# A change to a kernel

A Trainium2 kernel in raw Bass. Each change is traced through the code before it is run; then its result is given, and at the end why.

## The inputs

From the reference program:

~~~python
kernel_name = 'mk_vit_tower_d1_tok_img512_r4_c966cf'
~~~

The reference program's inputs, by name, type and shape:

~~~text
x: float32 [64, 3, 224, 224]
L0_tok_W: float32 [128, 2352]
L0_tok_b: float32 [128]
L0_tok_class_token: float32 [1, 128]
L0_tok_pos_embed: float32 [65, 128]
L0_attn_Wq: float32 [128, 128]
L0_attn_bq: float32 [128]
L0_attn_Wk: float32 [128, 128]
L0_attn_bk: float32 [128]
L0_attn_Wv: float32 [128, 128]
L0_attn_bv: float32 [128]
L0_attn_Wo: float32 [128, 128]
L0_attn_bo: float32 [128]
L0_ffn_ln_scale: float32 [128]
L0_ffn_ln_bias: float32 [128]
L0_ffn_shared_in_w: float32 [512, 128]
L0_ffn_shared_out_w: float32 [128, 256]
L0_ffn_shared_out_b: float32 [128]
L0_ffn_expert_in_w: float32 [512, 128]
L0_ffn_expert_out_weight: float32 [8, 128, 256]
L0_ffn_expert_out_bias: float32 [8, 128]
L0_ffn_group_gate_w: float32 [2, 128]
L0_ffn_expert_gate_w: float32 [8, 128]
L0_ffn_group_bias: float32 [2]
L0_ffn_expert_bias: float32 [8]
~~~

## The kernel

This version passes the check below. Parts that the changes do not touch are left out, as marked.

~~~python
from contextlib import ExitStack
import numpy as np
import concourse.bass as bass
from concourse import mybir
F32 = mybir.dt.float32
F32R = mybir.dt.float32r
ALU = mybir.AluOpType
ACT = mybir.ActivationFunctionType
AX = mybir.AxisListType
IMAGES, CHANNELS, SIDE, GRID = 64, 3, 224, 8
PATCH = SIDE // GRID
NPATCH = GRID * GRID
SEQ = NPATCH + 1
# ... lines 14 to 18 left out
GROUPS = IMAGES // GROUP_IMAGES
TOK = GROUP_IMAGES * NPATCH
TILES = TOK // 128
HEADS, DH = 8, 16
HP = HEADS // 2
# ... lines 24 to 59 left out
def need(engine, event, g, k=None):
    value = event.per * g + (event.per if k is None else k)
    if isinstance(value, int) and value <= 0:
        return
    engine.wait_ge(event.sem, value)
def vit_tower(nc, A, out):
    ctx = ExitStack()
    with ctx:
        def sb(name, shape, dt=F32):
            return ctx.enter_context(nc.sbuf_tensor(name, shape, dt))
        def ps(name, shape):
            return ctx.enter_context(nc.psum_tensor(name, shape, F32))
# ... lines 72 to 113 left out
        k_bd = sb("k_bd", [128, GROUP_IMAGES, HP, SEQ])
        v_bd = sb("v_bd", [128, IMAGES // 2, 2, HP, 32])
        shift = [sb(f"shift{i}", [128, HP, 2, SEQ]) for i in range(2)]
        probs = [sb(f"probs{i}", [128, HP, 2 * NPATCH]) for i in range(2)]
        exp_cls = sb("exp_cls", [128, TILES, HP, 2])
        patch_sum = sb("patch_sum", [128, TILES, HP, 2])
        row_max = [sb(f"row_max{i}", [128, 2, 2 * 2]) for i in range(2)]
        row_sum = sb("row_sum", [128, TILES, HP, 2])
        row_rec = sb("row_rec", [128, TILES, HP, 2])
        probs_t = [sb(f"probs_t{i}", [128, 512]) for i in range(2)]
        attn_patch = [sb(f"attn_patch{i}", [128, 8, 2, DH]) for i in range(2)]
        p_cls = [sb(f"p_cls{i}", [128, 2, HP, 2]) for i in range(2)]
        attn_cls = [sb(f"attn_cls{i}", [128, 2, HP, 2, DH]) for i in range(2)]
        attn_nat = sb("attn_nat", [128, TILES, HP, 2, DH])
# ... lines 128 to 159 left out
        routed = sb("routed", [128, TILES, D])
        y_out = sb("y_out", [128, TOK])
        free = [b[:, i * D:(i + 1) * D] for b in (hidden[:, 0], hidden[:, 1], y_out, routed.rearrange("p t d -> p (t d)"))
                for i in range(4)]
        (bk_row, bo_row, cls_row, pos0_row, h_cls, hn_cls, hn_cls_t, q_cls_raw, q_cls, k_cls_raw, k_cls, qn_cls, v_cls,
         cc_mul) = free[:14]
        w_in_raw, w_eout_raw = silu, prod
        cls_stats = sb("cls_stats", [128, 6])
        cls_mv = sb("cls_mv", [128, 2])
        cls_var = sb("cls_var", [128, 1])
        cls_rstd = sb("cls_rstd", [128, 1])
        k_cls_sum = sb("k_cls_sum", [128, 3 * HEADS])
        k_cls_t = sb("k_cls_t", [128, 1])
        qn_cls_t = sb("qn_cls_t", [128, 1])
        v_cls_hp = sb("v_cls_hp", [128, HP, DH])
        bo2 = sb("bo2", [128, D])
        cc_row = sb("cc_row", [128, HEADS])
        cc_pick = sb("cc_pick", [128, HEADS])
        cc_col = sb("cc_col", [128, 1])
        v_cls_rows = sb("v_cls_rows", [128, D])
        h_cls_bo = sb("h_cls_bo", [128, D])
        tc_max0 = sb("tc_max0", [128, 4])
        tc_max = sb("tc_max", [128, 4])
        tc_shift = x_main[:, 8, 0:4 * NPATCH].rearrange("p (a m) -> p a m", m=NPATCH)
        tc_exp = x_main[:, 9, 0:4 * NPATCH].rearrange("p (a m) -> p a m", m=NPATCH)
        tc_cc = sb("tc_cc", [128, 4])
        tc_cc_exp = sb("tc_cc_exp", [128, 4])
        tc_sum = sb("tc_sum", [128, 3, 4])
        tc_prob = x_main[:, 10, 0:4 * NPATCH].rearrange("p (a m) -> p a m", m=NPATCH)
        tc_pcc = sb("tc_pcc", [128, 4])
        tc_pcc_bd = sb("tc_pcc_bd", [128, 2, 16, 2])
        tc_prob_t = sb("tc_prob_t", [128, 256])
        tc_own = x_main[:, 11, :].rearrange("p (b a h) -> p b a h", b=2, h=HEADS)
        tc_own_sum = sb("tc_own_sum", [128, 2, IMAGES // 2])
        table_row = sb("table_row", [128, 1])
        y_cls, routed_cls = x_main[:, 12, 0:D], x_main[:, 12, D:2 * D].rearrange("p (t d) -> p t d", d=D)
        tc_attn_t = x_main[:, 13, 0:IMAGES]
        acc = ps("acc", [128, 512])
        scores = ps("scores", [128, 2, 512])
# ... lines 199 to 206 stand in the diff
        x_used = ev("x_used", len(PIECES))
        xthi_done, xtlo_done, wt_done = ev("xthi_done"), ev("xtlo_done"), ev("wt_done", 0)
        stored = ev("stored", 32)
        acc_full, hT_done = ev("acc_full"), ev("hT_done")
        nat_full, nat_done = ev("nat_full"), ev("nat_done")
        bn1_done, mv1_step = ev("bn1_done", TILES), ev("mv1_step", 6)
        var1_done, rstd1_done = ev("var1_done"), ev("rstd1_done")
        hn_done, hnt_full, hnt_done = ev("hn_done", TILES), ev("hnt_full"), ev("hnt_done")
        k_full, kt_done, kbd_done = ev("k_full"), ev("kt_done"), ev("kbd_done", HP)
        q_full, qraw_done, ks_full = ev("q_full"), ev("qraw_done"), ev("ks_full")
        ks_step, cscore_done, qn_done = ev("ks_step", 2), ev("cscore_done"), ev("qn_done")
        qt_full, q_done = ev("qt_full"), ev("q_done", 2)
        v_full, v_done = ev("v_full"), ev("v_done", 2)
        s_full, max_done, sub_done = ev("s_full", TILES), ev("max_done", TILES), ev("sub_done", TILES)
        exp_done, psum_done = ev("exp_done", 2 * TILES), ev("psum_done", TILES)
        sum_done, rec_done = ev("sum_done", 2), ev("rec_done", 2)
        pt_full, pt_done, pv_full = ev("pt_full", TILES), ev("pt_done", TILES), ev("pv_full", TILES)
        pcls_done, acls_done = ev("pcls_done", 2), ev("acls_done", 4)
        o1_done, attn_done = ev("o1_done", 4), ev("attn_done", 8)
        ot_full, ot_done, y_full = ev("ot_full"), ev("ot_done"), ev("y_full")
        hbo_done, h2_done = ev("hbo_done"), ev("h2_done")
        bn2_done, mv2_step = ev("bn2_done", TILES), ev("mv2_step", 6)
        var2_done, rstd2_done = ev("var2_done"), ev("rstd2_done")
        z_done, zt_full, zt_done = ev("z_done", TILES), ev("zt_full"), ev("zt_done", 2)
        zlo_done = ev("zlo_done")
        hhi_done, hlo_done = ev("hhi_done", HC), ev("hlo_done", HC)
        whi_done, wlo_done = ev("whi_done", 0), ev("wlo_done", 0)
        g_full, shift_done, rexp_done = ev("g_full"), ev("shift_done"), ev("rexp_done")
        route_step, comb_done, count_done = ev("route_step", 17), ev("comb_done"), ev("count_done", 2)
        cnt_full, cnt_done = ev("cnt_full"), ev("cnt_done")
        ina_full, inb_full = ev("ina_full", 4), ev("inb_full", 4)
        silu_done, hid_done = ev("silu_done", 4), ev("hid_done", 4)
        sht_full, sht_done = ev("sht_full"), ev("sht_done")
        sh_full, ysh_done = ev("sh_full"), ev("ysh_done")
        e_full, prod_done = ev("e_full", 2 * TILES), ev("prod_done", 2 * TILES)
        tree1_done, tree2_done, tree_done = ev("tree1_done", TILES), ev("tree2_done", TILES), ev("tree_done", TILES)
        yout_done = ev("yout_done")
        table_done = ev("table_done", 2)
        pool_init = ev("pool_init", 0)
        hcls_step, cpow_step = ev("hcls_step", 0), ev("cpow_step", 0)
        cpe, cact, cdve = ev("cpe", 0), ev("cact", 0), ev("cdve", 0)
        tpe, tact, tdve = ev("tpe", 0), ev("tact", 0), ev("tdve", 0)
        POOL_INIT = 4
        first_loads = [(w_patch_tail[:, :], A["w_patch_tail"]), (const[:, :], A["const"])]
        row_loads = [(hidden[:, 0, :], A["rows"].to_broadcast([128, 4 * D])), (w_attn[:, :, :], A["w_attn"]),
                     (bq_row[:, :], A["bq_row"].to_broadcast([128, D]))]
        ffn_loads = [(w_in_raw[0][:, :], A["w_in"][:, 0]), (w_in_raw[1][:, :], A["w_in"][:, 1]),
                     (w_eout_raw[0][:, :, :], A["w_eout"][:, 0].rearrange("p (a e) d -> p a (e d)", e=EG)),
                     (w_eout_raw[1][:, :, :], A["w_eout"][:, 1].rearrange("p (a e) d -> p a (e d)", e=EG)),
                     (w_gate[:, :], A["w_gate"]), (gate_b[:, :], A["gate_b"].to_broadcast([128, NGATE])),
                     (w_sout[:, :, :], A["w_sout"]), (out_bias[:, :], A["out_bias"])]
        FIRST, ROW, FFN = 16 * len(first_loads), 16 * len(row_loads), 16 * len(ffn_loads)
        def groups(body):
            for g in range(GROUPS):
                body(g, g % 2)
        def has_next(g):
            return not (isinstance(g, int) and g == GROUPS - 1)
        def has_last(g):
            return not (isinstance(g, int) and g == 0)
        def has_patch(g):
            return g < GROUPS - 1
        def tail_ahead(g):
            return {1: 3, 2: 4, 3: 5, 4: 6, 6: 7}.get(g)
# ... lines 270 to 275 stand in the diff
            return isinstance(g, int) and g == GROUPS
        def ffn_banks(g, k):
            if is_class(g):
                bank = (O, acc)[k % 2]
                return bank[:, 0:64], bank[:, 64:128]
            even = (B0, B1) if g == GROUPS - 1 else (C0, C1)
            return even if k % 2 == 0 else (scores[:, 0, :], scores[:, 1, :])
        def is_int(g, value):
            return isinstance(g, int) and g == value
        def z_bank(g):
            return C0 if is_int(g, 0) else B1
        def gate_bank(g):
            return B0 if is_class(g) else C1
        def count_bank(g):
            return B0[:, 128:256] if is_class(g) else B1
        def shared_bank(g):
            return B0[:, 384:512] if is_class(g) else C0
        def shared_t_bank(g):
            return B0[:, 256:384] if is_class(g) else C0
        ysh_t = hn_t
        def expert_bank(u):
            return (C1, scores[:, 0, :], scores[:, 1, :], C0)[u % 4]
        block = ctx.enter_context(nc.Block())
        @block.sync
        def _(sp):
            def load_x(g):
                if isinstance(g, int) and g == 0:
                    load_tail(0)
                for i, (a, b) in enumerate(PIECES):
                    need(sp, x_used, g - 1, i + 1)
                    src = A["x_main"][bass.ds(g, 1), :, a:b, :].rearrange("g p j t -> (g p) j t")
                    sp.dma_start(x_main[:, a:b, :], src).then_inc(x_in[i].sem, 16)
                if not (isinstance(g, int) and g == 0):
                    load_tail(g)
            def load_tail(g):
                need(sp, xtlo_done, g - 1)
                src = A["x_tail"][bass.ds(g, 1), :, :].rearrange("g p t -> (g p) t")
                sp.dma_start(x_tail[:, :], src).then_inc(x_in[-1].sem, 16)
            def store(g):
                need(sp, yout_done, g)
                for b2 in range(2):
                    sp.dma_start(out_rows(g, b2), y_out[64 * b2:64 * b2 + 64, :].rearrange("n (t d) -> n t d", d=D))\
                        .then_inc(stored.sem, 16)
            load_x(0)
            for dst, src in ffn_loads:
                sp.dma_start(dst, src).then_inc(w_ffn.sem, 16)
            load_x(1)
            load_x(2)
            load_x(3)
            load_x(4)
            with sp.Fori(5, GROUPS) as g:
                store(g - 5)
                load_x(g)
            for g in range(GROUPS - 5, GROUPS):
                store(g)
            need(sp, yout_done, GROUPS)
            sp.dma_start(out[:, 0, :], y_cls[0:IMAGES, 0:D]).then_inc(stored.sem, 16)
            sp.wait_ge(stored.sem, 32 * GROUPS + 16)
        @block.tensor
        def _(pe):
            mm = nc.tensor.matmul
            def transposes(dst, tiles, rows=128):
                for t, src in enumerate(tiles):
                    last = nc.tensor.transpose(dst[0:rows, t * 128:(t + 1) * 128], src, ident)
                return last
            def patch(g, j0, j1):
                if j0 == 0:
                    need(pe, hT_done, g - 1)
                for j in range(j0, j1):
                    for i, (a, _) in enumerate(PIECES):
                        if j == a:
                            need(pe, x_in[i], g)
                            if isinstance(g, int) and g == 0:
                                pe.wait_ge(w_piece[i].sem, 16)
                    if j < NMAIN:
                        last = mm(acc[:, :], w_patch[:, j, :], x_main[:, j, :], start=(j == 0), stop=False)
                        if any(j == b - 1 for _, b in PIECES):
                            last.then_inc(x_used.sem, 1)
                    else:
                        need(pe, xtlo_done, g)
                        mm(acc[:, :], w_tail[:, :], x_tail_hi[:, :], start=False, stop=False)
                        mm(acc[:, :], w_tail[:, :], x_tail_lo[:, :], start=False, stop=True)\
# ... lines 358 to 365 stand in the diff
                need(pe, ot_done, g - 1)
                transposes(B1, [hn_nat[:, t * 128:(t + 1) * 128] for t in range(TILES)]).then_inc(hnt_full.sem, 1)
            def k_proj(g):
                need(pe, hnt_done, g)
                if not is_int(g, 1):
                    need(pe, zt_done, g - 1)
                mm(B1[:, :], wk[:, :], hn_t[:, :], start=True, stop=True).then_inc(k_full.sem, 1)
            def q_proj(g):
                need(pe, h2_done, g - 1)
                for t in range(TILES):
                    last = mm(B0[:, t * D:(t + 1) * D], hn_t[:, t * 128:(t + 1) * 128], wq[:, :], start=True, stop=True)
                last.then_inc(q_full.sem, 1)
            def k_sums(g):
                need(pe, kt_done, g)
                need(pe, o1_done, g - 1)
                for t in range(TILES):
                    last = mm(O[:, t * 16:(t + 1) * 16], k_t[:, t * 128:(t + 1) * 128], k_sel[:, :], start=True, stop=True)
                last.then_inc(ks_full.sem, 1)
            def v_proj(g):
                need(pe, qraw_done, g)
                for t in range(TILES):
                    last = mm(B0[:, t * D:(t + 1) * D], hn_t[:, t * 128:(t + 1) * 128], wv[:, :], start=True, stop=True)
                last.then_inc(v_full.sem, 1)
            def q_transpose(g):
                need(pe, qn_done, g)
                need(pe, kbd_done, g)
                transposes(B1, [q_nat[:, t * 128:(t + 1) * 128] for t in range(TILES)]).then_inc(qt_full.sem, 1)
            def score(g, p):
                if p == 0:
                    need(pe, q_done, g)
# ... lines 396 to 407 stand in the diff
            def prob_transpose(g, p):
                need(pe, exp_done, g, 2 * p + 2)
                dst = prob_bank(p)
                if p == 0:
                    need(pe, v_done, g)
                elif p == 1:
                    need(pe, q_done, g)
                else:
                    need(pe, pt_done, g, (1, 3)[p - 2])
                transposes(dst, [probs[p % 2][:, hp, :] for hp in range(HP)]).then_inc(pt_full.sem, 1)
            def prob_v(g, p):
                need(pe, pt_done, g, p + 1)
                if p == 0:
                    need(pe, v_done, g)
                    need(pe, cscore_done, g)
                elif p == 2:
                    need(pe, o1_done, g, 2)
                for hp in range(HP):
                    c = (p % 2) * 256 + hp * 64
                    pair = v_bd[:, bass.ds(g * TILES + p, 1), :, hp, :].rearrange("p a b c -> p (a b) c")
                    last = mm(O[:, c:c + 64].rearrange("p (b c) -> p b c", b=2), probs_t[p % 2][:, hp * 128:(hp + 1) * 128], pair,
                              start=True, stop=True)
                last.then_inc(pv_full.sem, 1)
            def attn_transpose(g):
                need(pe, attn_done, g)
                need(pe, pt_done, g, 2)
                if has_last(g):
                    need(pe, cnt_done, g - 1)
                transposes(B1, [attn_nat[:, t].rearrange("p h e d -> p (h e d)") for t in range(TILES)])\
                    .then_inc(ot_full.sem, 1)
            def out_proj(g):
                need(pe, ot_done, g)
                need(pe, pt_done, g)
                for t in range(TILES):
                    last = mm(B0[:, t * D:(t + 1) * D], attn_t[:, t * 128:(t + 1) * 128], wo[:, :],
                              start=True, stop=True)
                last.then_inc(y_full.sem, 1)
            def z_transpose(g):
                need(pe, z_done, g)
                if has_next(g):
# ... lines 448 to 457 left out
            def ffn_in(g, k, n):
# ... lines 459 to 462 left out
                elif is_int(g, GROUPS - 1) and k < 2:
# ... lines 464 to 466 left out
                elif k == 0:
                    need(pe, route_step, g, 2)
                    need(pe, prod_done, g - 1)
                elif k == 1:
                    need(pe, sub_done, g)
                else:
                    need(pe, hid_done, g, k - 1)
                need(pe, zlo_done, g)
                for bank, first, full in ((a_bank, c * 128, ina_full), (b_bank, H + c * 128, inb_full)):
                    cols = slice(first, first + 128)
                    mm(bank[:, 0:n], w_in_hi[:, net, cols], z_hi[:, 0:n], start=True, stop=False)
                    mm(bank[:, 0:n], w_in_hi[:, net, cols], z_lo[:, 0:n], start=False, stop=False)
                    mm(bank[:, 0:n], w_in_lo[:, net, cols], z_hi[:, 0:n], start=False, stop=True)\
                        .then_inc(full.sem, 1)
            def counts(g, tiles, rows):
                need(pe, count_done, g)
                if isinstance(g, int) and g == GROUPS - 1:
                    need(pe, hid_done, g, 3)
                elif not is_class(g):
                    need(pe, pt_done, g + 1, 2)
                else:
                    need(pe, route_step, g, 2)
                for t in range(tiles):
                    last = nc.tensor.transpose(count_bank(g)[0:BIAS_ROWS, t * 128:t * 128 + rows], count[0:rows, t, :],
                                               ident[0:rows, 0:rows])
                last.then_inc(cnt_full.sem, 1)
            def shared_t(g, n, parts=(0, 1)):
                dst = shared_t_bank(g)[:, 0:n]
                if 0 in parts:
                    need(pe, hid_done, g)
                    if is_class(g):
                        need(pe, cnt_done, g)
                    elif is_int(g, GROUPS - 1):
                        need(pe, prod_done, g - 1)
                    mm(dst, w_sout[:, 0, :], hidden[:, 0, 0:n], start=True, stop=False)
                if 1 in parts:
                    need(pe, cnt_done, g)
                    mm(dst, w_sout[:, 1, :], hidden[:, 1, 0:n], start=False, stop=False)
                    mm(dst, bias_s[:, :], count_t[:, 0:n], start=False, stop=True).then_inc(sht_full.sem, 1)
            def shared_natural(g, tiles, rows):
                need(pe, sht_done, g)
                for t in range(tiles):
                    last = nc.tensor.transpose(shared_bank(g)[0:rows, t * D:(t + 1) * D], ysh_t[:, t * 128:t * 128 + rows],
                                               ident)
                last.then_inc(sh_full.sem, 1)
            def expert(g, u, rows):
                t, half = u // 2, u % 2
                if u == 0:
                    need(pe, hlo_done, g)
                    if is_int(g, GROUPS - 1):
                        need(pe, route_step, g, 2)
                    if not (isinstance(g, int) and g >= GROUPS - 2):
                        need(pe, nat_done, g + 2)
                elif u == 1 and not (isinstance(g, int) and g >= GROUPS - 1):
                    need(pe, sub_done, g + 1)
                elif u == 3:
                    need(pe, ysh_done, g)
                elif u >= 4:
                    need(pe, prod_done, g, u - 3)
                if isinstance(g, int) and g == GROUPS:
                    need(pe, prod_done, g - 1)
                dst = expert_bank(u)
                cols = slice(t * 128, t * 128 + rows)
                for c in range(HC):
                    w_hi, w_lo = (w[:, c, half * EG:(half + 1) * EG, :].rearrange("p e d -> p (e d)")
                                  for w in (w_eout_hi, w_eout_lo))
                    h_hi, h_lo = hidden_hi[:, c, cols], hidden_lo[:, c, cols]
                    mm(dst[0:rows, :], h_hi, w_hi, start=(c == 0), stop=False)
                    mm(dst[0:rows, :], h_hi, w_lo, start=False, stop=False)
                    last = mm(dst[0:rows, :], h_lo, w_hi, start=False, stop=(c == HC - 1))
                last.then_inc(e_full.sem, 1)
            def class_columns():
                pe.wait_ge(cdve.sem, 9)
                nc.tensor.transpose(C0[:, 0:128], k_cls[:, :], ident)
                nc.tensor.transpose(C0[:, 128:256], qn_cls[:, :], ident).then_inc(cpe.sem, 1)
            def class_scores():
                need(pe, cscore_done, GROUPS - 1)
                need(pe, hT_done, GROUPS - 1)
                for half in range(2):
                    last = nc.tensor.transpose(acc[:, half * 128:(half + 1) * 128],
                                               cls_scores[:, half * 128:(half + 1) * 128], ident)
                last.then_inc(tpe.sem, 1)
            def class_probs():
                pe.wait_ge(tdve.sem, 11)
                for half in range(2):
                    last = nc.tensor.transpose(acc[:, 256 + half * 128:256 + (half + 1) * 128],
                                               tc_prob[:, 2 * half:2 * half + 2, :].rearrange("p b m -> p (b m)"), ident)
                last.then_inc(tpe.sem, 1)
            def class_values(half):
                if half == 0:
                    pe.wait_ge(tact.sem, 3)
                    need(pe, o1_done, GROUPS - 1)
                    pe.wait_ge(cdve.sem, 20)
                for pair in range(16 * half, 16 * half + 16):
                    for b2, bank in ((0, acc), (1, O)):
                        r = slice(64 * b2, 64 * b2 + 64)
                        mm(bank[:, pair * HEADS:(pair + 1) * HEADS],
                           v_bd[r, pair, b2, :, :].rearrange("p h c -> p (h c)"),
                           tc_prob_t[r, pair * HEADS:(pair + 1) * HEADS], start=True, stop=True)
                if half:
                    mm(O[:, 256:256 + IMAGES], v_cls_rows[:, :], tc_pcc_bd[:, :, :, :].rearrange("p a b c -> p (a b c)"),
                       start=True, stop=True).then_inc(tpe.sem, 1)
            def class_out():
                pe.wait_ge(tdve.sem, 15)
                mm(acc[0:IMAGES, 128:256], tc_attn_t[:, :], wo[:, :], start=True, stop=True).then_inc(tpe.sem, 1)
            patch(0, 0, NMAIN)
            pe.wait_ge(wt_done.sem, 2)
            patch(0, NMAIN, NMAIN + 1)
            to_natural(0, 0)
            patch(1, 0, 1)
            pe.wait_ge(w_row.sem, ROW)
            pe.wait_ge(hcls_step.sem, 4)
            nc.tensor.transpose(B1[:, 0:128], hn_cls[:, :], ident).then_inc(cpe.sem, 1)
            patch(1, 1, 2)
            pe.wait_ge(cact.sem, 1)
            mm(O[:, 0:128], hn_cls_t[:, :], wq[:, :], start=True, stop=True)
            mm(O[:, 128:256], hn_cls_t[:, :], wk[:, :], start=True, stop=True)
            mm(O[:, 256:384], hn_cls_t[:, :], wv[:, :], start=True, stop=True)
            mm(O[:, 384:512], bv_col[:, 0:1].to_broadcast([128, 128]), wo[:, :], start=True, stop=True)\
                .then_inc(cpe.sem, 1)
            patch(1, 2, 4)
            normed_t(0)
            patch(1, 4, AHEAD)
            def attention_first(g, par, nxt):
                if nxt:
# ... lines 592 to 600 stand in the diff
                expert(g - 1, 0, 128)
                prob_v(g, 2)
                prob_transpose(g, 3)
                shared_t(g - 1, TOK)
                prob_v(g, 3)
                shared_natural(g - 1, TILES, 128)
# ... lines 607 to 627 stand in the diff
                    counts(g - 1, TILES, 128)
                    shared_t(g - 1, TOK, (0,))
                prob_v(g, 3)
                to_natural(g + 1, 1 - par)
                if last:
                    shared_t(g - 1, TOK, (1,))
                    expert(g - 1, 0, 128)
                    shared_natural(g - 1, TILES, 128)
            def body(g, par):
                nxt, last = has_next(g), has_last(g)
                lean = not has_patch(g)
                def fill(j0, j1):
                    if lean:
                        return
                    if last:
                        first = SHARE * (g - 1)
                        for n in range(first + j0, min(first + j1, (NMAIN + 1) * (GROUPS - 3))):
                            p, j = divmod(n, NMAIN + 1)
                            patch(3 + p, j, j + 1)
                    elif j1 <= 3:
                        patch(1, AHEAD + 8 + 2 * j0 - (j0 > 0), AHEAD + 9 + 4 * (j1 > 1))
                    else:
                        a, b = FIRST_FILL[j0], FIRST_FILL[j1]
                        patch(2, a, b)
                def fill_first(j0, j1):
                    if not last:
                        patch(2, j0, j1)
                k_proj(g)
                if not last:
                    patch(1, AHEAD, AHEAD + 2)
                if last and not is_int(g, 1):
                    gates(g - 1, TILES, 128)
                if not last:
                    class_columns()
                    patch(1, AHEAD + 2, AHEAD + 4)
                q_proj(g)
                if not last:
                    patch(1, AHEAD + 4, AHEAD + 6)
                if is_int(g, 1):
                    z_transpose(0)
                if last:
                    k_sums(g)
                v_proj(g)
                if not last:
                    pe.wait_ge(cdve.sem, 12)
                    k_sums(g)
                    patch(1, AHEAD + 6, AHEAD + 8)
                if is_int(g, 1):
                    gates(0, TILES, 128)
                    pe.wait_ge(wlo_done.sem, 6)
                if last:
                    ffn_in(g - 1, 0, TOK)
                    ffn_in(g - 1, 1, TOK)
                if not nxt:
                    class_scores()
                q_transpose(g)
                if last:
                    ffn_in(g - 1, 2, TOK)
# ... lines 686 to 692 stand in the diff
                else:
                    attention_filled(g, par, last, fill)
                fill_first(13, 15)
                attn_transpose(g)
                if last and not lean:
                    expert(g - 1, 1, 128)
                fill_first(15, 16)
                out_proj(g)
                if last and not lean:
                    expert(g - 1, 2, 128)
                fill_first(16, 18)
                if not last:
                    normed_t(g + 1)
                    fill_first(18, NMAIN + 1)
                elif nxt:
                    normed_t(g + 1)
                else:
                    class_probs()
                    class_values(0)
                    z_transpose(g)
                if last:
                    expert(g - 1, 3, 128)
                if last:
                    expert(g - 1, 4, 128)
                    expert(g - 1, 5, 128)
                if nxt and last:
                    z_transpose(g)
                elif not nxt:
                    ffn_in(g, 0, TOK)
                if last:
                    expert(g - 1, 6, 128)
                    expert(g - 1, 7, 128)
            groups(body)
            L = GROUPS - 1
            gates(L, TILES, 128)
            for k in range(1, 4):
                ffn_in(L, k, TOK)
            class_values(1)
            counts(L, TILES, 128)
            shared_t(L, TOK, (0,))
# ... lines 733 to 757 left out
        def _(act):
            def go(dst, src, func=ACT.Copy, **kw):
                return nc.scalar.activation(dst, src, func, **kw)
# ... lines 761 to 763 left out
            def natural(g, par):
                need(act, nat_full, g)
                need(act, h2_done, g - 2)
                go(h_nat[par][:, :], C1[:, :]).then_inc(nat_done.sem, 1)
# ... lines 768 to 778 left out
            def v_blocks(g):
                need(act, v_full, g)
                for b2 in range(2):
                    r = slice(64 * b2, 64 * b2 + 64)
                    go(v_bd[r, bass.ds(g * TILES, TILES), b2, :, :], B0[r, :].rearrange("p (a h c) -> p a h c", h=HP, c=32))\
                        .then_inc(v_done.sem, 1)
            def k_blocks(g):
                need(act, k_full, g)
                for hp in range(HP):
# ... lines 788 to 791 left out
            def exps(g, p):
                need(act, sub_done, g, p + 1)
# ... lines 794 to 812 left out
            def z_out(g, n):
                need(act, zt_full, g)
                need(act, inb_full, g - 1)
                for dst in (z_hi, z_t):
                    go(dst[:, 0:n], z_bank(g)[:, 0:n], ACT.Identity, scale=ln_scale[:, 0:1], bias=ln_bias[:, 0:1])\
                        .then_inc(zt_done.sem, 1)
            def hidden_high(g, c, n):
                need(act, hid_done, g, HC + c + 1)
# ... lines 821 to 826 left out
            def silus(g, k, n):
                need(act, inb_full if is_class(g) else ina_full, g, k + 1)
                if k >= 2:
                    need(act, hid_done, g, k - 1)
# ... lines 831 to 843 left out
            for dst, src in first_loads:
                act.dma_start(dst, src).then_inc(w_first.sem, 16)
            for dst, src in row_loads:
                act.dma_start(dst, src).then_inc(w_row.sem, 16)
# ... lines 848 to 862 left out
            def class_columns():
                act.wait_ge(cpe.sem, 3)
                go(k_cls_t[:, :], C0[:, 0:1]).then_inc(cact.sem, 1)
                go(qn_cls_t[:, :], C0[:, 128:129]).then_inc(cact.sem, 1)
                act.wait_ge(cact.sem, 3)
                for hp in range(HP):
                    r = slice(32 * hp, 32 * hp + 32)
                    go(k_bd[r, :, hp, NPATCH:SEQ], k_cls_t[r, 0:1].unsqueeze(2).to_broadcast([32, GROUP_IMAGES, 1]))\
# ... lines 871 to 888 left out
            def attention_filled(g, par, last):
# ... lines 890 to 897 left out
                elif tail_ahead(g):
# ... lines 899 to 966 left out
        def _(dve):
# ... lines 968 to 984 left out
                need(dve, step, g, 6)
                v.tensor_scalar(var[r, T], m[r, 5, T], scale / D, offset, ALU.mult, ALU.add).then_inc(var_done.sem, 1)
            def normalise(dst, src, mv, rstd, done, tiles, rows):
                for t in range(tiles):
                    v.tensor_scalar(dst[0:rows, t * 128:(t + 1) * 128], src[0:rows, t * 128:(t + 1) * 128],
                                    mv[0:rows, 0, t:t + 1], rstd[0:rows, t:t + 1], ALU.subtract, ALU.mult)\
                        .then_inc(done.sem, 1)
            def tokens(g, par):
                need(dve, acc_full, g)
                v.scalar_tensor_tensor(h_t[par][:, :].rearrange("p (b n) -> p b n", n=NPATCH),
                                       acc[:, :].rearrange("p (b n) -> p b n", n=NPATCH), tok_b[:, 0:1],
                                       pos_t[:, :].unsqueeze(1).to_broadcast([128, GROUP_IMAGES, NPATCH]),
                                       ALU.add, ALU.mult).then_inc(hT_done.sem, 1)
            def norm1(g, par):
                need(dve, nat_done, g)
                moments(h_nat[par], stats1, mv1, var1, 1.0, LN_EPS, bn1_done, mv1_step, var1_done, g, TILES, 128)
            def norm1_scale(g, par):
                need(dve, rstd1_done, g)
                normalise(hn_nat, h_nat[par], mv1, rstd1, hn_done, TILES, 128)
            def q_add(g):
                need(dve, q_full, g)
                need(dve, qt_full, g - 1)
                v.tensor_tensor(q_nat[:, :].rearrange("p (t d) -> p t d", d=D),
                                B0[:, :].rearrange("p (t d) -> p t d", d=D),
                                bq_row[:, :].unsqueeze(1).to_broadcast([128, TILES, D]), ALU.add)\
                    .then_inc(qraw_done.sem, 1)
            def q_norm(g):
                need(dve, ks_full, g)
                sums = O[:, 0:TILES * 16].rearrange("p (t n) -> p t n", n=16)
                v.tensor_scalar(q_sum_eps[:, :, :], sums[:, :, 0:HEADS], ATTN_EPS, None, ALU.add).then_inc(ks_step.sem, 1)
                v.tensor_copy(cls_scores[:, bass.ds(g * (TILES * HEADS), TILES * HEADS)]
                              .rearrange("p (t n) -> p t n", n=HEADS), sums[:, :, HEADS:16]).then_inc(cscore_done.sem, 1)
                need(dve, ks_step, g, 1)
                v.reciprocal(q_rec[:, :, :], q_sum_eps[:, :, :]).then_inc(ks_step.sem, 1)
                need(dve, ks_step, g, 2)
                need(dve, qraw_done, g)
                v.scalar_tensor_tensor(q_nat[:, :].rearrange("p (h d) -> p h d", d=DH),
                                       q_nat[:, :].rearrange("p (h d) -> p h d", d=DH), 0.0,
                                       bcast(q_rec[:, :, :].rearrange("p t h -> p (t h)"), DH), ALU.max, ALU.mult)\
# ... lines 1024 to 1030 stand in the diff
                v.tensor_tensor(shift[p % 2][:, :, :, :].rearrange("p (a h) b m -> p a (h b) m", a=2), s,
                                bcast(row_max[p % 2][:, :, :], SEQ), ALU.subtract)\
                    .then_inc(sub_done.sem, 1)
            def row_sums(g, p):
                need(dve, exp_done, g, 2 * p + 2)
                v.tensor_reduce(patch_sum[:, p], probs[p % 2][:, :, :].rearrange("p h (b m) -> p h b m", b=2), AX.X,
                                ALU.add).then_inc(psum_done.sem, 1)
                if p % 2:
                    half = p // 2
                    pair = slice(2 * half, 2 * half + 2)
                    need(dve, psum_done, g, p + 1)
                    v.tensor_tensor(row_sum[:, pair], patch_sum[:, pair], exp_cls[:, pair], ALU.add)\
                        .then_inc(sum_done.sem, 1)
                    need(dve, sum_done, g, half + 1)
                    need(dve, pcls_done, g - 1, half + 1)
                    v.reciprocal(row_rec[:, pair], row_sum[:, pair])\
                        .then_inc(rec_done.sem, 1)
            def attn_scale(g, half):
                need(dve, pv_full, g, 2 * half + 2)
                need(dve, rec_done, g, half + 1)
                o = O[:, :].rearrange("p (a b e d) -> p a b e d", a=8, b=2, e=2)
                for e in range(2):
                    r = slice(64 * e, 64 * e + 64)
                    rec = row_rec[r, 2 * half:2 * half + 2].rearrange("p a h b -> p (a h) b")
                    v.tensor_tensor(attn_patch[half][r], o[r, :, :, e, :], bcast(rec, DH), ALU.mult)\
                        .then_inc(o1_done.sem, 1)
            def attn_sum(g, half):
                need(dve, acls_done, g, 2 * half + 2)
                need(dve, o1_done, g, 2 * half + 2)
                if half == 0:
                    need(dve, ot_full, g - 1)
                cls = attn_cls[half][:, :, :, :, :].rearrange("p a h b d -> p (a h) b d")
                dst = attn_nat[:, 2 * half:2 * half + 2].rearrange("p a h e d -> p (a h) e d")
                for b2 in range(2):
                    for e in range(2):
                        o, r = slice(64 * b2, 64 * b2 + 64), slice(64 * e, 64 * e + 64)
                        v.tensor_tensor(dst[o, :, e, :], attn_patch[half][r, :, b2, :], cls[r, :, b2, :], ALU.add)\
                            .then_inc(attn_done.sem, 1)
            def residual(g, par):
                need(dve, y_full, g)
# ... lines 1071 to 1152 left out
            def hidden_mul(g, k, n):
# ... lines 1154 to 1156 left out
                dst = silu[c] if net else hidden[:, c]
                v.tensor_tensor(dst[:, 0:n], silu[k % 2][:, 0:n], ffn_banks(g, k)[1][:, 0:n], ALU.mult)\
                    .then_inc(hid_done.sem, 1)
            def shared_add(g, src, tiles, rows):
# ... lines 1161 to 1163 left out
                dst = y_cls if is_class(g) else y_out
                v.tensor_tensor(dst[0:rows, 0:tiles * D], shared_bank(g)[0:rows, 0:tiles * D],
# ... lines 1166 to 1273 left out
            def class_own():
                dve.wait_ge(tpe.sem, 3)
                for b2, bank in ((0, acc), (1, O)):
                    v.tensor_tensor(tc_own[:, b2], bank[:, 0:256].rearrange("p (a h) -> p a h", h=HEADS),
# ... lines 1278 to 1317 left out
            def body(g, par):
# ... lines 1319 to 1340 left out
                elif last and has_last(g - 1):
# ... lines 1342 to 1413 left out
        def _(pool):
# ... lines 1415 to 1428 left out
            def class_value(g, half):
# ... lines 1430 to 1435 left out
                for a in range(2):
                    q.tensor_tensor(attn_cls[half][:, a],
                                    p_cls[half][:, a].unsqueeze(3).to_broadcast([128, HP, 2, DH]),
                                    v_cls_hp[:, :, :].unsqueeze(2).to_broadcast([128, HP, 2, DH]), ALU.mult)\
# ... lines 1440 to 1495 left out
            def body(g, par):
# ... lines 1497 to 1507 left out
                elif tail_ahead(g):
# ... lines 1509 to 1539 left out
OUT_SHAPE = (IMAGES, SEQ, D)
# ... lines 1541 to 1588 left out
~~~

## The check

Each version is built for the chip and then run in the instruction-level simulator with its race detector on. The run must end, and the outputs must be finite and agree with the reference within bounds. A version can fail by a data race, a semaphore race, a deadlock, NaN or inf, wrong values, a read of memory that it has not written, or a refusal by the build. The simulator fills memory that was never written with NaN and refuses most reads of bytes that still belong to an earlier tile.

## Change 1, to the kernel above

~~~diff
--- before.py
+++ after.py
@@ -199,8 +199,8 @@
         B0 = ps("B0", [128, 512])
         B1 = ps("B1", [128, 512])
         O = ps("O", [128, 512])
-        C0 = ps("C0", [128, 512])
-        C1 = ps("C1", [128, 512])
+        C = ps("C", [128, 2, 512])
+        C0, C1 = C[:, 0, :], C[:, 1, :]
         w_piece = [ev(f"w_piece{i}", 0) for i in range(len(PIECES))]
         w_first, w_row, w_ffn = ev("w_first", 0), ev("w_row", 0), ev("w_ffn", 0)
         x_in = [ev(f"x_in{i}", 16) for i in range(len(PIECES) + 1)]
@@ -270,6 +270,8 @@
         def out_rows(g, b2):
             rows = out.rearrange("(g t b) n d -> g b n t d", t=TILES, b=2)
             return rows[bass.ds(g, 1), b2, 1:SEQ, :, :].rearrange("g n t d -> (g n) t d")
+        def score_banks(p):
+            return C if p % 2 else scores
         def prob_bank(p):
             return (B0, B1, B0, B0)[p]
         def is_class(g):
@@ -358,8 +360,7 @@
                             .then_inc(acc_full.sem, 1)
             def to_natural(g, par):
                 need(pe, hT_done, g)
-                if not (isinstance(g, int) and g <= 1):
-                    need(pe, hid_done, g - 2)
+                need(pe, sub_done, g - 1)
                 transposes(C1, [h_t[par][:, t * 128:(t + 1) * 128] for t in range(TILES)]).then_inc(nat_full.sem, 1)
             def normed_t(g):
                 need(pe, hn_done, g)
@@ -396,12 +397,12 @@
                     if has_last(g):
                         need(pe, hid_done, g - 1)
                 else:
-                    need(pe, sub_done, g, p)
+                    need(pe, sub_done, g, p - 1)
                 for b2 in range(2):
                     b = 2 * p + b2
                     for half in range(2):
                         r, pairs = slice(64 * half, 64 * half + 64), slice(2 * half, 2 * half + 2)
-                        dst = scores[:, half, 0:HP * SEQ].rearrange("p (h b m) -> p h b m", h=2, b=2)[:, :, b2, :]
+                        dst = score_banks(p)[:, half, 0:HP * SEQ].rearrange("p (h b m) -> p h b m", h=2, b=2)[:, :, b2, :]
                         last = mm(dst, q_mask[r, b, :, :].rearrange("p e n -> p (e n)"),
                                   k_bd[r, b, pairs, :].rearrange("p h m -> p (h m)"), start=True, stop=True)
                 last.then_inc(s_full.sem, 1)
@@ -592,9 +593,9 @@
                     to_natural(g + 1, 1 - par)
                 prob_transpose(g, 0)
                 score(g, 2)
+                score(g, 3)
                 prob_transpose(g, 1)
                 prob_v(g, 0)
-                score(g, 3)
                 prob_v(g, 1)
                 counts(g - 1, TILES, 128)
                 prob_transpose(g, 2)
@@ -607,21 +608,27 @@
                 expert(g - 1, 1, 128)
                 expert(g - 1, 2, 128)
             def attention_filled(g, par, last, fill):
-                fill(3, 5)
+                fill(*((1, 5) if last else (3, 5)))
                 prob_transpose(g, 0)
-                fill(5, 6)
-                prob_v(g, 0)
+                if not last:
+                    fill(5, 6)
+                    prob_v(g, 0)
                 score(g, 2)
-                fill(*((6, 8) if last else (6, 9)))
+                if not last:
+                    fill(6, 9)
+                score(g, 3)
+                if last:
+                    fill(5, 7)
                 prob_transpose(g, 1)
-                fill(*((8, 9) if last else (9, 10)))
+                fill(*((7, 9) if last else (9, 10)))
+                if last:
+                    prob_v(g, 0)
                 prob_v(g, 1)
-                score(g, 3)
-                fill(*((9, 11) if last else (10, 13)))
+                fill(*((9, 12) if last else (10, 13)))
                 prob_transpose(g, 2)
-                fill(*((11, 12) if last else (13, 14)))
+                fill(*((12, 13) if last else (13, 14)))
                 prob_v(g, 2)
-                fill(*((12, 15) if last else (14, 18)))
+                fill(*((13, 15) if last else (14, 18)))
                 prob_transpose(g, 3)
                 fill(*((15, SHARE) if last else (18, NMAIN + 1)))
                 if last:
@@ -686,7 +693,8 @@
                     ffn_in(g - 1, 3, TOK)
                 fill(0, 1)
                 score(g, 0)
-                fill(1, 3)
+                if not last:
+                    fill(1, 3)
                 score(g, 1)
                 if lean:
                     attention_first(g, par, nxt)
@@ -1024,7 +1032,7 @@
                     .then_inc(qn_done.sem, 1)
             def row_maxes(g, p):
                 need(dve, s_full, g, p + 1)
-                s = scores[:, :, 0:HP * SEQ].rearrange("p a (c m) -> p a c m", m=SEQ)
+                s = score_banks(p)[:, :, 0:HP * SEQ].rearrange("p a (c m) -> p a c m", m=SEQ)
                 v.tensor_reduce(row_max[p % 2][:, :, :], s, AX.X, ALU.max).then_inc(max_done.sem, 1)
                 need(dve, max_done, g, p + 1)
                 need(dve, exp_done, *((g, 2 * (p - 1)) if p >= 2 else (g - 1, 2 * (p + 3))))
~~~

### Trace

1. Hunks in order.
- C0 and C1 become `C[:, 0, :]` and `C[:, 1, :]` of one `[128, 2, 512]` PSUM tensor.
- `score_banks(p)` gives C for odd p and scores for even p.
- `to_natural` drops `hid_done` of g-2 and takes `need(pe, sub_done, g - 1)`.
- `score` for p>0 waits for `sub_done` at p-1 instead of p, and writes `score_banks(p)`.
- `attention_first` issues `score(g, 3)` earlier.
- `attention_filled` reorders fills, `prob_v(g, 0)` and `score(g, 3)`.
- `body` keeps `fill(1, 3)` between scores 0 and 1 only when not last.
- `row_maxes` reads `score_banks(p)`, and the `shift` subtraction uses the same `s`.

2. Space and shapes. PSUM is acc 1, scores 2, B0, B1, O 3 and C 2, which makes 8 banks both before and after. A half of C is 512 fp32, one bank. A score output stays inside `0:HP * SEQ` = 260 columns of one half, so no matmul crosses a bank. VectorE reads one PSUM tensor per instruction, with the same pattern over C as over scores. Users such as `C1[:, :]` and `C0[:, 0:128]` slice a 2-D view and address the same bytes. Legal.

3. Score counts. TILES = 512/128 = 4 and GROUPS = 8.
- `score(g, 1)` waits for 4g, which covers all subs of the previous group, its p=3 in C among them. At g=0 the value is 0 and is skipped.
- `score(g, 2)` waits for 4g+1: sub 0, the last reader of scores.
- `score(g, 3)` waits for 4g+2: sub 1, the last reader of C.

The two-deep rotation is right in itself.

4. Do older contents of C survive until read when `score(g, 1)` overwrites them? For g≥1, ffn k=2 of g-1 used C0/C1, and score 0 has `need(pe, hid_done, g - 1)`, all 4. Gates of g-1 in C1 lie before ffn k=0, whose `route_step` wait is unchanged. `to_natural(g)` is read by ACT, and `hn_done` behind `nat_done` gates `normed_t`. At g=0, `class_columns` left C0; ACT reads both columns before its own `act.wait_ge(cact.sem, 3)` and the k_bd writes. Its place against the `kbd_done` increments is in unprinted lines.

5. `to_natural`. `to_natural(0)` waits for 4·(-1)+4 = 0 and is skipped. In `attention_filled` at g, `to_natural(g + 1)` waits for 4g+4, after all four scores have been issued, so it can be met. The dropped `hid_done` g-1 is already waited for by score 0 of g. In `attention_first` the call comes before scores 2 and 3 and would wait for 4g+4 with only two scores issued. Is it reached? `lean = not has_patch(g)` holds only at g=7, and `nxt` is False there. Not reached, so no deadlock from it.

6. Fill coverage. Last: (0,1),(1,5),(5,7),(7,9),(9,12),(12,13),(13,15),(15,SHARE). Contiguous. Not last: (0,1),(1,3),(3,5),(5,6),(6,9),(9,10),(10,13),(13,14),(14,18),(18,NMAIN+1). Contiguous and as before.

7. Do moved fills cross a `hT_done` wait? 2352 pixels per patch give NMAIN = 18 full slices and a tail, 19 units. Five patches make 95 units over six groups, so SHARE is presumably 16. Patch ends fall at g=2 j=2, g=3 j=5, g=4 j=8, g=5 j=11 and g=6 j=14.
- g=2: j=3 waits for tokens of patch 3, with scores 0 and 1 issued, as before.
- g=3: j=5 used to precede `score(g, 2)` and now follows `score(g, 3)`, which needs sub 1. If DVE had `tokens(4)` queued ahead of sub 1, the two would block each other. DVE's body is left out, so this stays open.
- g=5: j=12 now precedes `prob_v(g, 2)`. The printed `pv_full` reader is `attn_scale`, needing counts 2 or 4, so nothing needs that third one alone.
- g=4 and g=6 keep a similar order.

8. `prob_v(g, 0)` after `prob_transpose(g, 1)`: the transposes go to B0 and B1, the copies to `probs_t[0]` and `probs_t[1]`, and `prob_v` waits for its own `pt_done`. `prob_transpose(g, 2)` follows both. Fine.

9. Who overwrites C after score 3, in the filled groups? `shared_t(g - 1, TOK, (0,))` in C0 comes after `prob_transpose(g, 3)`, whose wait is `exp_done` 8, and exps follow `sub_done`. `expert(g - 1, 0)` in C1 waits for `nat_done` of g+1, behind `to_natural(g + 1)`, which waited for all subs. Ordered.

10. The same for g=7. PE order: transpose 0, score 2, score 3 (writes C0 and C1), transpose 1, prob_v 0, prob_v 1, counts(6), transpose 2, `expert(g - 1, 0, 128)`, prob_v 2, transpose 3, shared_t. `expert_bank(0)` is C1. The waits of expert(6, 0) are `need(pe, hlo_done, g)` at 6; the `nat_done` wait is switched off by `g >= GROUPS - 2`, since 6 ≥ 6. The `sub_done` wait for g+1 stands only at u=1.

11. What orders sub 3 of group 7, a DVE read of C1, before expert(6, 0)? Transpose 2 waits for `exp_done` 6, thus subs 0 to 2 only. Transpose 3, with `exp_done` 8, is behind the expert. `prob_v(g, 1)` waits for `pt_done` 2. counts waits for `count_done` of 6 and `pt_done` 2. Before the change sub 3 read scores, and expert 0 in C1 needed no such wait; expert 1 carried it. Now `row_maxes(7, 3)` and the subtraction read C[:, 1] while expert 0 may write all 512 columns of C1 in every quadrant. The Trainium skill's PSUM page makes TensorE writing and VectorE reading one bank × quadrant a collision, besides the overwritten data. `count_done` or `hlo_done` of 6, if raised behind sub 3, could close it; both producers are left out. Hidden work of group 6 finished at `hid_done` 6, before score 0 of group 7, so nothing printed pushes its low parts behind sub 3.

12. shared_t(6) in C0 at g=7 sits behind transpose 3 and is ordered. Experts 1 and 2 have the u=1 wait. The later `gates(L)` and experts in C1 come after that.

13. Weighing. The rotation, counts, fills and `to_natural` hold on printed lines. The `tokens(4)` blockage is possible only with an odd DVE order. The strongest finding is expert(6, 0) on C1 against the group-7 reads of score 3, with no printed wait between them. The forecast is a data race on C1 in the last group, with real doubt because the producers of `hlo_done` and `count_done` are unseen.

Verdict before the run: it fails with a data race (chance of passing: 40 in 100).

### Result

The version failed with a data race.

~~~text
PsumBankConflict: PSUM bank conflict (core 0): PE WRITE(C) and the earlier DVE READ(C) both use PSUM bank 7, partitions 0-31, and nothing orders them: the earlier instruction is DVE instruction #741 and engine PE is only synchronized with DVE instructions through #737.
Prior Instruction I-4669 : DVE TensorReduce wait:S[s_full]>=32 out=[dt.float32@row_max1_set:[[8, 128], [1, 8]]] in=[dt.float32@C_set:[[1024, 128], [512, 2], [65, 4], [1, 65]]] op=AluOpType.max axis=AxisListType.X  update:S[max_done]++1
Current Instruction I-2129 :  PE Matmult wait:S[hlo_done]>=14 out=[dt.float32@C_set+512:[[1024, 128], [1, 512]]] in=[dt.float32r@w_eout_hi_set:[[2048, 128], [1, 512]], dt.float32r@hidden_hi_set:[[1024, 128], [1, 128]]] start_tensor_calc=True stop_tensor_calc=False tile_size=(128, 128) tile_position=(0, 0) 
~~~

## Trying a fix

Step 11 found this: DVE I-4669 is `row_maxes(7, 3)` (`s_full` 32), and PE I-2129, waiting for `hlo_done` 14, is `expert(6, 0)` in C1, bank 7. DVE #741 lies beyond #737. `expert(6, 0)` must wait for `sub_done` 32.

~~~diff
--- before.py
+++ after.py
@@ -519,4 +519,6 @@
                     if not (isinstance(g, int) and g >= GROUPS - 2):
                         need(pe, nat_done, g + 2)
+                    if is_int(g, GROUPS - 2):
+                        need(pe, sub_done, g + 1)
                 elif u == 1 and not (isinstance(g, int) and g >= GROUPS - 1):
                     need(pe, sub_done, g + 1)
~~~

The added wait is for 4·7+4 = 32, raised by the subtraction of p=3, the last DVE read of C in group 7. `score(7, 3)` is already issued, and the simulator ran I-4669 before the expert's matmul, so the reduction does not need that expert; a deadlock is unlikely. The remaining doubt is a later conflict on C that the first report hid, in class work or left-out waits. Chance of passing: 87 in 100.

The patched version passed the check.

The run confirms the cause and that no later fault stops the simulator check; the patched version was not run on a chip. The patch cures the fault: `expert(6, 0)`, and with it the TensorE work queued behind it, now starts only after sub 3 of group 7. The forecast's "the last DVE read of C in group 7" is false: `shared_add` for group 6 later reads `shared_bank(g)`, which is C0. The subtraction of p=3 is the last DVE read of the scores in C, which is what the wait has to cover.

## Why change 1 failed

A TensorE write and a VectorE read in one PSUM bank and quadrant must be ordered; the rule comes from the message and the Trainium skill's PSUM page. Before the change, sub 3 read `scores`, whose first expert user is u=1 through `expert_bank`, so the wait there protected it. By that page a chip could be harmed too, with a collision error and wrong reads if the two overlap in time; if the expert writes before sub 3 has read, sub 3 reads overwritten data (not run).

The trace in hindsight. The forecast was right. Step 11 decided it, and the result settles its doubt about left-out producers: neither `hlo_done` nor `count_done` supplied the order.

Step 7 has one false phrase, "g=4 and g=6 keep a similar order": at g=4, j=8 stood in `fill(8, 9)` before `score(g, 3)` and now stands in `fill(7, 9)` after it. Its SHARE of 16 and NMAIN of 18 were inferred, since the lines that set them are left out. The possible blockage by `tokens(4)` did not occur: the patched version keeps that fill order and ran to its end. The order of `class_columns` in step 4 also rested on unprinted lines, and the patched version keeps it.

To carry over. When a reader moves to other PSUM banks, list every later writer of those banks in each group variant, the last group included, and check that each is ordered after the reader, by a wait of its own or by one that already comes before it. A wait that stands only at a later instruction, where the old banks were reused, does not order an earlier writer of the new ones.
